# A change to a kernel

A Trainium2 kernel in raw Bass. Each change is traced through the code before it is run; then its result is given, and at the end why.

## The inputs

From the reference program:

~~~python
kernel_name = 'mk_macaron_d1_jaxref_r8_57dfd8'
~~~

The reference program's inputs, by name, type and shape:

~~~text
L0_attn_hidden_states: float32 [4, 1024, 128]
L0_attn_Wq: float32 [128, 128]
L0_attn_bq: float32 [128]
L0_attn_Wk: float32 [128, 128]
L0_attn_bk: float32 [128]
L0_attn_Wv: float32 [128, 128]
L0_attn_bv: float32 [128]
L0_attn_Wo: float32 [128, 128]
L0_attn_bo: float32 [128]
L0_ffn_gate_w: float32 [8, 128]
L0_ffn_w_gate: float32 [8, 512, 128]
L0_ffn_w_up: float32 [8, 512, 128]
L0_ffn_w_down: float32 [8, 128, 512]
~~~

## The kernel

This version passes the check below. Parts that the changes do not touch are left out, as marked.

~~~python
import numpy as np
import concourse.bass as bass
from concourse import mybir
from concourse.alu_op_type import AluOpType as ALU
from contextlib import ExitStack
F32 = mybir.dt.float32
BF16 = mybir.dt.bfloat16
I32 = mybir.dt.int32
ACT = mybir.ActivationFunctionType
AX = mybir.AxisListType
B, N, D = 4, 1024, 128
E, I = 8, 512
CAP = N // E * 2
H, HD = 16, 8
P = 128
CH = N // P
T = B * CH
# ... lines 18 to 20 left out
HT = HB * CH
ROWS_H = HB * E
EPS = 1e-5
SCALE = float(HD) ** -0.5
G = 4
NQ = B * G
ROUNDS = 10
NF = 11 + ROUNDS
NIT = 4 * E
RUN = 2 * E
EARLY = 12
TURN = 46
ROWS = 51
LD = 16 * 19
SEARCH = (0, 1, 2, 3, 4, 5, 16, 17, 18, 19, 20, 21)
def tables():
    place = {}
    for n in range(NF):
        place[divmod(4 + n, 4)] = ("f", 1, n)
    place[8, 0] = ("s", 0)
# ... lines 41 to 49 stand in the diff
    late[32 * (NQ - 2) + 54] = ("p", 2, 0)
    late[32 * (NQ - 2) + 63] = ("p", 2, 1)
    order = [("f", 0, n) for n in range(NF)]
    order += [place[at] for at in sorted(place) if at[0] < RUN]
    order += [late[at] for at in sorted(late)]
    order += [place[at] for at in sorted(place) if at[0] >= RUN]
    side = {key: i for i, key in enumerate(order)}
    behind = {(8, 1): ("p", 0, 0), (8, 4): ("p", 0, 1), (12, 1): ("p", 1, 0), (12, 4): ("p", 1, 1)}
    ring, m = {}, 0
    for q in range(NQ):
        for a in range(32):
# ... lines 61 to 66 left out
    for u, at in ((4, 22), (5, 28), (6, 32), (7, 37)):
        for i in range(4):
            window[divmod(at + i, 32)] = ("PR", u, i)
    win = {window[at]: i for i, at in enumerate(sorted(window))}
    return place, late, side, behind, ring, m, window, win
def program(nc, t, x1, out, zd, qk, vp, md, ud, dd, rd):
    ctx = ExitStack()
    with ctx:
        def sb(name, shape, dt):
            return ctx.enter_context(nc.sbuf_tensor(name, shape, dt))
        def pb(name, shape, dt=F32):
            return ctx.enter_context(nc.psum_tensor(name, shape, dt))
        def sem(name):
            return ctx.enter_context(nc.semaphore(name))
        place, late, side, behind, ring, RINGS, window, win = tables()
        X = sb("X", [P, T, D], F32)
# ... lines 83 to 85 left out
        Z = sb("Z", [P, HT, D], F32)
# ... lines 87 to 137 left out
        half = sb("half", [P, CH, ROWS_H], F32)
# ... lines 139 to 145 left out
        xg = [sb(f"xg{i}", [P, HB * SH, D], F32) for i in range(2)]
        wg = [sb(f"wg{i}", [P, I], F32) for i in range(2)]
        wu = [sb(f"wu{i}", [P, I], F32) for i in range(2)]
        wd = [sb(f"wd{i}", [P, IC, D], F32) for i in range(2)]
        turn = sb("turn", [P, P], F32)
        cos = sb("cos", [P, N], F32)
        sin = sb("sin", [P, N], F32)
        wq = sb("wq", [P, 2, D], F32)
        wqT = sb("wqT", [P, 2, D], F32)
        wr = sb("wr", [P, 2, D], F32)
        bq = sb("bq", [P, 2], F32)
        br = sb("br", [P, 2], F32)
        wv = sb("wv", [P, D], F32)
        bvc = sb("bvc", [P, 1], F32)
        bvb = sb("bvb", [P, D], F32)
        wo = sb("wo", [P, D], F32)
        bo = sb("bo", [P, D], F32)
# ... lines 163 to 171 left out
        U = [sb(f"U{i}", [P, N], F32) for i in range(3)]
        mx2 = sb("mx2", [P, 3, 4, CH, 2], F32)
        mx = sb("mx", [P, 4, CH], F32)
        onesm = sb("onesm", [P, 4, CH], F32)
        mres = sb("mres", [P, 4, CH], F32)
        mparts = sb("mparts", [P, 4, 3, CH], BF16)
        mT = sb("mT", [96, P], BF16)
        scr = sb("scr", [P, 4, N], F32)
        num, den = scr[:, 0:2, :], scr[:, 2:4, :]
        room = onehot[:, :, :, :].rearrange("p b c s -> p (b c s)").bitcast(F32).rearrange("p (i n) -> p i n", i=2)
        pairs = {4: (scr[:, 0, :], scr[:, 2, :]), 5: (scr[:, 1, :], scr[:, 3, :]), 6: (room[:, 0, :], room[:, 1, :]),
                 7: (U[1][:, :], U[2][:, :])}
# ... lines 184 to 190 stand in the diff
        sg = Pt[:, 1, 0, :].rearrange("p (i n) -> p i n", i=2)
        hid = [Pt[:, 2 + i, :, :].rearrange("p a (b n) -> p (a b) n", b=2) for i in range(2)]
        pS = pb("pS", [P, 3, 512])
        pA = [pb(f"pA{i}", [P, 2, 512]) for i in range(2)]
        pO = pb("pO", [P, 512])
        pG = [pS[:, 0, :], pS[:, 1, :]]
        pU = [pS[:, 2, :], pO[:, :]]
        pI, pT = pA[0][:, 0, :], pA[0][:, 1, :]
        sidebank, pY = pA[1][:, 0, :], pA[1][:, 1, :]
        last_bank = [pY, pT, pI, sidebank]
        s_early = sem("early")
        s_const = sem("const")
        s_aconst = sem("aconst")
        s_x = [sem(f"x{b}") for b in range(B)]
# ... lines 205 to 211 left out
        s_zst = sem("zst")
# ... lines 213 to 245 left out
        s_scat = [sem(f"scat{b}") for b in range(B)]
# ... lines 247 to 266 left out
        s_rows = sem("rows")
        s_mt = sem("mt")
        s_mT = sem("mT")
        s_md = sem("md")
        s_mrow = [sem(f"mrow{i}") for i in range(3)]
        s_S = sem("S")
        s_exp = sem("exp")
        s_pv = sem("pv")
        s_U = sem("U")
        s_ust = [sem(f"ust{i}") for i in range(3)]
        s_nd = [sem(f"nd{i}") for i in range(2)]
# ... lines 278 to 283 stand in the diff
        def by_batch(a):
            return a.rearrange("(b c p) d -> b p c d", c=CH, p=P)
        def bank_of_use(key):
            return pA[ring[key] % 2][:, 0, :] if key in ring else sidebank
        def written(key):
            return (s_A, ring[key] + 1) if key in ring else (s_side, side[key] + 1)
        def was_read(key):
            return (s_Ar, ring[key] + 3) if key in ring else (s_room, side[key] + 1)
        def signal_read(key):
            return s_Ar if key in ring else s_room
# ... lines 294 to 300 stand in the diff
                return s_lsub, b + 1
            if i // B == 1:
                return (s_side, side["s", 1 + g] + 1) if b < 2 else (s_win, win["T", g] + 1)
            return written(("f", i // 2 if i < B else i // 2 - 2, g))
        def batches(j):
            h = j // E % 2
            return 2 * h, 2 * h + 1
        def adds_before(j):
            return 256 * (j // RUN) + 32 * (j % E)
        def bank_of(k, n):
            return (65 * k + n + (n >= TURN)) % 3
        block = ctx.enter_context(nc.Block())
        @block.sync
        def _(sp):
            x_in, x2_out = by_batch(t["x"]), by_batch(out)
            x1_in, zd_out = [[by_batch(a)[b] for a in halves_of for b in range(HB)] for halves_of in (x1, zd)]
            def load_x(b, a):
                sp.dma_start(X[:, b * CH:(b + 1) * CH, :], a[b]).then_inc(s_x[b], 16)
# ... lines 319 to 325 left out
            def store_z(i):
                sp.wait_ge(s_zlo, i + 1)
                sp.wait_ge(s_zhi, i + 1)
                sp.dma_start(zd_out[i % B], Z[:, i % 2 * CH:(i % 2 + 1) * CH, :]).then_inc(s_zst, 16)
# ... lines 330 to 346 left out
            for a, b in ((turn[:, :], t["turn"]), (wqT[:, :, :], t["wqkT"]), (wq[:, :, :], t["wqk"]), (bq[:, :], t["bqk"]),
                         (wv[:, :], t["wv"]), (wo[:, :], t["wo"]), (bvc[:, :], t["bv"]),
                         (bo[:, :], t["bo"].partition_broadcast(P)), (cos[:, :], t["cos"]), (sin[:, :], t["sin"])):
# ... lines 350 to 352 left out
            def store_parts(u):
                b, op = u // 2, u % 2
                sp.wait_ge(s_parts, u + 1)
                for g in range(G):
                    for r in range(2):
                        sp.dma_start(qk[op, b * G + g, r].rearrange("k p n -> p k n"),
                                     parts[32 * g + 16 * r:32 * g + 16 * r + 16, u % 2, :, :]).then_inc(s_partst[u % 2], 16)
            def store_values(b):
# ... lines 361 to 364 left out
                sp.dma_start(vp[b * G:(b + 1) * G].rearrange("g p f -> p g f"),
                             vst.rearrange("p g c h k -> p g (c h k)")).then_inc(s_vst, 16)
            def load(q):
# ... lines 368 to 373 left out
                if q == 2:
                    sp.wait_ge(s_vst, 16 * B)
                    sp.wait_ge(s_rows, 8)
                if q == G:
                    for i in range(2):
                        sp.wait_ge(s_partst[i], 128 * B)
                for op, dst, blocks in ((0, Qst[k], ((0, 0, 3), (3, 0, 2), (5, 0, 1))),
                                        (1, Kst[k], ((0, 0, 1), (1, 0, 1), (2, 0, 1), (3, 1, 1), (4, 1, 1), (5, 2, 1)))):
                    for r in range(2):
                        rows = qk[op][:, r].rearrange("q k (d j) n -> q (k d) (j n)", j=2)[q]
                        for block, part, n in blocks:
                            sp.dma_start(dst[64 * r + 8 * block:64 * r + 8 * (block + n), :, :].rearrange("p j n -> p (j n)"),
                                         rows[8 * part:8 * (part + n), :]).then_inc(s_ld[k], 16)
# ... lines 387 to 395 left out
            def store(q):
                k = q % 3
                sp.wait_ge(s_U, 2 * q + 3)
                for h in range(4):
                    sp.dma_start(ud[q, h], U[k][32 * h:32 * h + 8, :]).then_inc(s_ust[k], 16)
                    sp.dma_start(dd[q, h:h + 1], U[k][32 * h + 8:32 * h + 9, :]).then_inc(s_ust[k], 16)
            def load_results(b):
                end = min(G * (b + 1), NQ - 1)
                for k in range(3):
                    sp.wait_ge(s_ust[k], 16 + 128 * len(range(k, end, 3)))
                if b >= 2:
# ... lines 407 to 432 stand in the diff
            for j in range(2, 11):
                load_weights(j)
            for b in range(2):
                sp.wait_ge(s_scat[b], 256)
                load_x(b, x1_in)
            for j in range(11, 15):
                load_weights(j)
            store_values(0)
            store_parts(0)
            load_weights(15)
# ... lines 443 to 448 left out
            for b in range(2, B):
# ... lines 450 to 460 left out
            for q in range(1, NQ):
                store(q - 1)
                if q in (6, 10, 14):
                    load_inverse(q // 4 - 1)
                if q + 2 < NQ:
# ... lines 466 to 469 left out
                if q == 3:
                    sp.wait_ge(s_roped, 8)
                    sp.dma_start(cos[:, :], t["gate"].rearrange("e d -> (e d)").partition_broadcast(P)).then_inc(s_gate_rows, 16)
                if q == 13:
                    store_z(8)
                    store_z(9)
                if q + 1 < NQ:
                    maxima(q + 1)
                if q in (4, 8, 12):
                    load_results(q // 4 - 1)
                if q in (5, 9, 13):
                    store_inverse(q // 4 - 1)
                if q == 9:
                    write_out(0)
# ... lines 484 to 492 stand in the diff
            store_z(11)
            for j in range(19, NIT):
                load_weights(j)
        @block.gpsimd
        def _(pool):
            GP = nc.gpsimd
            GP.memset(ones[:, :], 1.0).then_inc(s_fill, 1)
            GP.memset(halves[:, :, :], 0.5).then_inc(s_fill, 1)
            rows = [(vst, 1.0), (onesm[:, :, :], 1.0)]
            for i in range(2):
                rows += [(Kst[i][64 * r + 32:64 * r + 64, :, :], -1.0) for r in range(2)]
            for n, (a, value) in enumerate(rows):
                GP.memset(a, value).then_inc(s_rows, 1)
                pool.wait_ge(s_rows, n + 1)
            def gather(j):
                p = j % 2
                if j % E == 0:
                    pool.wait_ge(s_zst, 32 * (j // E + 1))
# ... lines 511 to 518 left out
            def scatter(j):
                acc = x1[j // E] if j < RUN else out
                rows = idxo if j >= NIT - E else idx
                if j == 0:
                    pool.wait_ge(s_copy, 32)
                for k in range(HB * SH):
# ... lines 525 to 535 left out
                    pool.indirect_dma_start(
                        acc, bass.IndirectOffsetOnAxis(rows[j % 6][:, k:k + 1], 0),
                        ye[j % 2][:, k, :], None, compute_op=ALU.add
                    ).then_inc(s_scat[batches(j)[k // SH]], 16)
            def gains(hh):
# ... lines 541 to 547 left out
                GP.tensor_tensor(half[:, :, :], affc[:, :, :], halves[:, :, :], ALU.mult).then_inc(s_vals, 1)
                pool.wait_ge(s_vals, n + 1)
                GP.tensor_copy(v[:, :, 2], flat(half)).then_inc(s_vals, 1)
                pool.wait_ge(s_vals, n + 2)
                GP.tensor_tensor(flat(res[0]), flat(half), v[:, :, 2], ALU.subtract).then_inc(s_vals, 1)
# ... lines 553 to 566 left out
            def product(u, i):
                a = pairs[u][i]
                pool.wait_ge(s_winr, win["PR", u, 2 * i + 1] + 1)
                GP.tensor_tensor(a, a, (cos, sin)[i][:, :], ALU.mult).then_inc(s_mul, 1)
# ... lines 571 to 584 left out
            def add_bias(b):
                pool.wait_ge(s_zhi, B + b + 1)
                for n in range(b * CH, (b + 1) * CH):
                    last = GP.tensor_tensor(X[:, n, :], X[:, n, :], bo[:, :], ALU.add)
                last.then_inc(s_xb, 1)
            chain = [0]
            def link(ins):
                chain[0] += 1
                ins.then_inc(s_gp, 1)
                pool.wait_ge(s_gp, chain[0])
            def fold(result, a):
                width = a.shape[-1]
                while width > 2:
                    width //= 2
# ... lines 599 to 611 stand in the diff
                link(GP.tensor_scalar(xmean[:, :], xsum[:, :], 1.0 / D, None, ALU.mult))
                link(GP.tensor_tensor(z, x, wide(xmean), ALU.subtract))
# ... lines 614 to 619 stand in the diff
                    link(GP.tensor_tensor(error[:, :], error[:, :], xvar[:, :], ALU.mult))
                    link(GP.tensor_scalar(error[:, :], error[:, :], -0.5, 1.5, ALU.mult, ALU.add))
                    link(GP.tensor_tensor(guess[:, :], guess[:, :], error[:, :], ALU.mult))
                for part, sem in ((slice(0, 4), s_zlo), (slice(4, 8), s_zhi)):
# ... lines 624 to 629 stand in the diff
                for e in experts:
                    for i in range(2):
                        last = GP.tensor_tensor(both[:, i, :, :], z, gate_rows[:, e + i, :].unsqueeze(1).to_broadcast([P, CH, D]),
                                                ALU.mult)
                    link(last)
                    fold(scores[:, b, e:e + 2, :], both)
            def below_largest(b):
                ts = slice(b * CH, (b + 1) * CH)
                by_token = scores[:, b, :, :].rearrange("p e t -> p t e")
                pool.wait_ge(s_lmax, 1)
                GP.tensor_tensor(lsub[:, ts, :], by_token, lmax[:, ts].unsqueeze(2).to_broadcast([P, CH, E]),
                                 ALU.subtract).then_inc(s_lsub, 1)
            def affinities():
                pool.wait_ge(s_lexp, 3)
                link(GP.tensor_tensor(lsub[:, :, 0:E // 2], lexp[:, :, 0:E // 2], lexp[:, :, E // 2:E], ALU.add))
# ... lines 645 to 647 left out
                for b in range(HB):
                    ts = slice(b * CH, (b + 1) * CH)
# ... lines 650 to 653 left out
                for b in range(HB):
                    ts = slice(b * CH, (b + 1) * CH)
# ... lines 656 to 663 left out
            GP.tensor_tensor(bvb[:, :], ones[:, :], bvc[:, 0:1].to_broadcast([P, D]), ALU.mult).then_inc(s_bvb, 1)
# ... lines 665 to 688 left out
            pool.wait_ge(s_vst, 16 * B)
# ... lines 690 to 700 left out
            def context(b):
                pool.wait_ge(s_nd[b % 2], 32 * (b // 2 + 1))
                pool.wait_ge(s_den[b % 2], 256 * (b // 2 + 1))
                GP.tensor_tensor(num[:, b % 2, :], num[:, b % 2, :], den[:, b % 2, :], ALU.mult).then_inc(s_ctx, 1)
            for q in range(1, NQ):
                if q in (7, 11, 15):
                    context(q // 4 - 1)
# ... lines 708 to 712 left out
                if q <= B:
                    add_bias(q - 1)
                if q == 8:
                    normalise(8)
# ... lines 717 to 720 left out
                if q == 11:
                    normalise(9)
                if q == 12:
                    logits(1, (0, 2))
                if q == 13:
                    logits(1, (4, 6))
                    pool.sem_inc(s_logits, 1)
                    below_largest(0)
                    below_largest(1)
                if q == 14:
                    affinities()
                    gains(2)
# ... lines 733 to 740 stand in the diff
                    gains(3)
            scatter(NIT - 1)
            for b in range(B):
                pool.wait_ge(s_scat[b], 512)
        @block.scalar
        def _(act):
            S = nc.scalar
            def deviation(i):
                act.wait_ge(s_ve, nth(i))
                S.activation(sd[:, tiles(i)], veps[:, tiles(i)], ACT.Sqrt).then_inc(s_sd, 1)
            def normalise(i, first=0, end=CH):
                act.wait_ge(s_shift, nth(i))
                if i >= 2 and not first:
                    act.wait_ge(*turned(i - 2))
                    if i in (2, 3, 4, 5, 10, 11):
                        act.wait_ge(s_zst, 32 * min(i // 2, 3))
                for n in range(first, end):
                    r = i % B * CH + n
                    last = S.activation(Z[:, i % 2 * CH + n, :], X[:, r, :], ACT.Identity, bias=shift[:, r:r + 1], scale=rstd[:, r:r + 1])
                    if n == CH // 2 - 1:
                        last.then_inc(s_zlo, 1)
                if end == CH:
                    last.then_inc(s_zhi, 1)
# ... lines 764 to 774 left out
            def values_out(u, bank):
# ... lines 776 to 779 left out
                for g in range(G):
# ... lines 781 to 801 left out
            def between(it, k):
                key = place.get((it, k))
# ... lines 804 to 807 left out
                if (it, k) == (0, 1):
                    deviation(2)
                    deviation(3)
                if (it, k) == (0, 3):
                    normalise(2, 0, 4)
                if (it, k) == (0, 4):
                    normalise(2, 4)
                if (it, k) == (1, 0):
                    normalise(3, 0, 4)
                if (it, k) == (1, 1):
                    normalise(3, 4)
                if (it, k) == (10, 3):
                    deviation(4)
                    deviation(5)
                if (it, k) == (10, 4):
                    normalise(4, 0, 4)
                if (it, k) == (11, 0):
                    normalise(4, 4)
                if (it, k) == (11, 1):
                    normalise(5, 0, 4)
                if (it, k) == (11, 2):
                    normalise(5, 4)
                if (it, k) == (13, 1):
                    middle(0)
# ... lines 832 to 846 stand in the diff
                if j % RUN >= 2:
                    for b in batches(j - 2):
                        act.wait_ge(s_scat[b], adds_before(j - 2) + 32)
                for k in range(HB * SH):
                    last = S.activation(ye[j % 2][:, k, :], pY[:, k * D:(k + 1) * D], ACT.Copy, scale=gain[j % 6][:, k:k + 1])
                last.then_inc(s_ye, 1)
            def turn_tokens(j):
                act.wait_ge(s_xtr, j + 1)
                if j >= 2:
                    act.wait_ge(s_up, 4 * (j - 1))
                S.activation(xt[:, j % 2, :], pT, ACT.Copy).then_inc(s_xt, 1)
# ... lines 858 to 877 left out
            deviation(0)
            normalise(0, 4)
            deviation(1)
            normalise(1, 4)
# ... lines 882 to 908 left out
            deviation(6)
            deviation(7)
            act.wait_ge(s_sd, 8)
            S.activation(warm[:, :], sd[:, 0:8], ACT.Exp)
            normalise(6)
            turned_half(0)
            turned_half(1)
            normalise(7)
# ... lines 917 to 942 left out
            def result(q, half):
                k = q % 3
                act.wait_ge(s_pv, 16 * q + 8 * half + 12)
                act.wait_ge(s_ust[k], 128 * (q // 3) + 16)
                S.activation(U[k][:, half * 512:(half + 1) * 512], pO[:, :], ACT.Copy).then_inc(s_U, 1)
            def group(q):
                k = q % 3
                for s in range(16):
                    for j in range(2):
# ... lines 952 to 960 left out
                        if 4 * s + 2 * j + 2 == TURN and q + 1 < NQ:
# ... lines 962 to 976 left out
            for q in range(NQ):
                group(q)
            act.wait_ge(s_pv, 16 * NQ + 1)
            turn_tokens(RUN)
            result(NQ - 1, 1)
# ... lines 982 to 986 left out
        def _(pe):
# ... lines 988 to 998 left out
            def front(hh, n):
                bank, sem = open_bank(("f", hh, n))
                i = 2 * hh + (n // 2 if n < 4 else 0) + (4 if hh >= 2 else 0)
                if n < 4:
                    pe.wait_ge((s_zlo, s_zhi)[n % 2], i + 1)
                    for k in range(4):
                        last = M.transpose(bank[:, k * P:(k + 1) * P], Z[:, 4 * n + k, :], ident[:, :])
# ... lines 1006 to 1036 left out
            def project_values(u, bank):
                b, op = u // 2, u % 2
                for k in range(4):
                    c = b % 2 * CH + 4 * op + k
                    last = M.matmul(bank[:, k * D:(k + 1) * D], ZT[:, c * P:(c + 1) * P], wv[:, :], start=True, stop=True)
                return last
            def setup(m):
                bank, sem = open_bank(("s", m))
                if m == 0:
                    pe.wait_ge(s_aconst, 16 * 10)
                    pe.wait_ge(s_bvb, 1)
                    for op in range(2):
                        M.matmul(bank[:, op * D:(op + 1) * D], wqT[:, op, :], turn[:, :], start=True, stop=True)
                    M.matmul(bank[:, 256:258], turn[:, :], bq[:, :], start=True, stop=True)
                    last = M.matmul(bank[:, 384:512], bvb[:, :], wo[:, :], start=True, stop=True)
                elif m < 5:
                    pe.wait_ge((s_zhi, s_zlo)[m % 2], 4 + (m - 1) // 2 + 1)
                    for k in range(4):
                        last = M.transpose(bank[:, k * P:(k + 1) * P], Z[:, 4 * (m - 1) + k, :], ident[:, :])
                else:
                    u, i = divmod(m - 5, 5)
# ... lines 1058 to 1064 left out
            def project_out(b, g):
                bank, sem = open_bank(("p", b, g))
                pe.wait_ge(s_ctx, b + 1 if b < 3 else b + 1 + g)
                for k in range(4):
                    last = M.matmul(bank[:, k * D:(k + 1) * D], num[:, b % 2, (4 * g + k) * P:(4 * g + k + 1) * P], wo[:, :],
# ... lines 1070 to 1078 left out
            def between(it, k):
                if (it, k) in place:
                    use(place[it, k])
# ... lines 1082 to 1110 left out
            def down(j, ks):
# ... lines 1112 to 1116 left out
                for k in ks:
                    for i in range(IC):
                        last = M.matmul(pY[:, k * D:(k + 1) * D], hid[p][:, i, k * P:(k + 1) * P], wd[p][:, i, :],
# ... lines 1120 to 1122 left out
            def last_down(j):
# ... lines 1124 to 1127 left out
                pe.wait_ge(*was_read(("s", 24) if j < RUN else ("f", 3, NF - 1)))
                for i in range(IC):
                    pe.wait_ge(s_hid, 4 * j + i + 1)
                    for k in range(4):
                        last = M.matmul(last_bank[k][:, 0:D], hid[p][:, i, k * P:(k + 1) * P], wd[p][:, i, :],
# ... lines 1133 to 1135 left out
            def expert(it):
# ... lines 1137 to 1139 left out
                if it == RUN:
                    pe.wait_ge(s_U, 2 * NQ + 1)
# ... lines 1142 to 1162 left out
            for n in range(8, NF):
# ... lines 1164 to 1169 left out
            def piece(q, a):
                k, j, c, half = q % 3, a // 16, (a // 2) % 8, a % 2
                pe.wait_ge(s_Ar, ring[q, a] + 1)
                for r in range(2):
                    last = M.matmul(pA[ring[q, a] % 2][:, r, :], Qst[k][64 * r:64 * r + 48, j, c * P:(c + 1) * P],
                                    Kst[k][64 * r:64 * r + 48, j, half * 512:(half + 1) * 512], start=True, stop=True)
# ... lines 1176 to 1182 left out
            def window_use(key):
# ... lines 1184 to 1187 left out
                if key[0] == "T":
                    g = key[1]
                    pe.wait_ge((s_zlo, s_zhi)[g % 2], 7 + g // 2)
                    for k in range(4):
                        last = M.transpose(bank[:, k * P:(k + 1) * P], Z[:, 4 * g + k, :], ident[:, :])
# ... lines 1193 to 1224 left out
            def values(q, s, a):
# ... lines 1226 to 1230 left out
                cols = slice(256 * a, 256 * a + 256)
                for h in range(4):
                    last = M.matmul(pO[32 * h:32 * h + 16, cols], Vst[k][:, s % 8, h, :],
# ... lines 1234 to 1238 left out
            def group(q):
                k = q % 3
                pe.wait_ge(s_mrow[k], 32 * (q // 3) + 32)
                ahead = [(q + 1, a) for a in range(EARLY, 32)] if q + 1 < NQ else []
                if q + 2 < NQ:
                    ahead += [(q + 2, a) for a in range(EARLY)]
                for s in range(16):
# ... lines 1246 to 1248 left out
                    for j in range(2):
# ... lines 1250 to 1255 left out
                        if n + 2 == TURN and q + 1 < NQ:
# ... lines 1257 to 1264 left out
                        at = 32 * q + 2 * s + j
                        if at in late:
                            if late[at] == ("f", 2, 5):
                                pe.wait_ge(s_Ar, RINGS + 2)
                            use(late[at])
                        if at == 32 * (NQ - 2) + 57:
                            compact(RUN)
                        if at == 32 * (NQ - 2) + 61:
                            compact(RUN + 1)
            for q in range(NQ):
                group(q)
            for s in (14, 15):
                for a in range(2):
                    values(NQ - 1, s, a)
                if s == 14:
                    turn_tokens(RUN)
            pe.wait_ge(s_exp, 64 * NQ + 2)
# ... lines 1282 to 1284 left out
        def _(dve):
# ... lines 1286 to 1291 left out
            def link(ins):
                dve.wait_ge(s_dve, mark(ins))
            def moments(i):
                if i < B:
                    dve.wait_ge(s_x[i], 16)
                elif i < 2 * B:
                    dve.wait_ge(s_x[i % B], 32)
                else:
                    dve.wait_ge(*was_read(("p", i % B, 1)))
                ts = range(i % B * CH, (i % B + 1) * CH)
                for n in ts:
                    last = V.bn_stats(stats[:, n % CH, :], X[:, n, :])
                link(last)
                for n in ts:
                    last = V.bn_aggr(mv[:, n, :], stats[:, n % CH, :])
                link(last)
                V.tensor_scalar(veps[:, tiles(i)], mv[:, tiles(i), 1], EPS, None, ALU.add).then_inc(s_ve, 1)
            def scale_and_shift(i):
                dve.wait_ge(s_sd, nth(i))
                link(V.reciprocal(rstd[:, tiles(i)], sd[:, tiles(i)]))
                V.scalar_tensor_tensor(shift[:, tiles(i)], mv[:, tiles(i), 0], -1.0, rstd[:, tiles(i)], ALU.mult, ALU.mult).then_inc(s_shift, 1)
            def compare(r, candidate):
                scan = mark(V.tensor_scalar(ge[:, :], affT[:, :], candidate.bitcast(F32), None, ALU.is_ge, ALU.add,
                                            accum_out=count[:, :]))
                if r:
                    link(V.tensor_tensor(thr[:, :], thr[:, :], step[:, :], ALU.bitwise_or))
                dve.wait_ge(s_dve, scan)
                V.tensor_scalar(passed[:, :], count[:, :], float(CAP), None, ALU.is_ge).then_inc(s_cnt, 1)
                if r + 1 < ROUNDS:
                    link(V.tensor_tensor(thrlow[:, :], thr[:, :], digits[:, r + 1:r + 2], ALU.bitwise_or))
            def front(hh, n):
# ... lines 1323 to 1327 left out
                if n == 4:
                    logits = bank[:, 0:HT * E].rearrange("p (t e) -> p t e", e=E)
                    link(V.reduce_max(lmax[:, :], logits, AX.X))
# ... lines 1331 to 1340 left out
                elif n < 8 + ROUNDS:
# ... lines 1342 to 1344 left out
                    if r + 1 < ROUNDS:
                        link(V.tensor_tensor(cand[:, :], thrlow[:, :], step[:, :], ALU.bitwise_or))
                        compare(r + 1, cand[:, :])
                    else:
                        link(V.tensor_tensor(thr[:, :], thr[:, :], step[:, :], ALU.bitwise_or))
                        at = thr[:, :].bitcast(F32)
                        V.tensor_scalar(gt[:, :], affE[:, :], at, None, ALU.is_gt, ALU.add, accum_out=cgt[:, :])
                        V.tensor_scalar(eq[:, :], affE[:, :], at, None, ALU.is_equal, ALU.add, accum_out=ceq[:, :]).then_inc(s_cnt, 1)
                elif n == 8 + ROUNDS:
# ... lines 1354 to 1356 left out
                    link(V.tensor_tensor_scan(eqrank[:, :], ones[:, :], eq[:, :], eqoff[:, :], ALU.mult, ALU.add))
                    link(V.scalar_tensor_tensor(seleq[:, :], eqrank[:, :], need[:, :], eq[:, :], ALU.is_le, ALU.mult))
                    V.scalar_tensor_tensor(sel[:, :], gt[:, :], 1.0, seleq[:, :], ALU.mult, ALU.add,
                                           accum_out=csel[:, :]).then_inc(s_cnt, 1)
                elif n == 9 + ROUNDS:
                    V.tensor_copy(seloff[:, :], bank[:, 0:1]).then_inc(signal_read(key), 1)
                    dve.wait_ge(*was_read(key))
                    link(V.tensor_tensor_scan(rank[:, :], ones[:, :], sel[:, :], seloff[:, :], ALU.mult, ALU.add))
# ... lines 1365 to 1369 left out
            def affinities(hh):
                dve.wait_ge(s_lexp, hh + 1)
                link(V.reduce_sum(lsum[:, :], lexp[:, :, :], AX.X))
                link(V.reciprocal(lrec[:, :], lsum[:, :]))
                link(V.memset(thr[:, :], 0))
                for b in range(HB):
                    ts = slice(b * CH, (b + 1) * CH)
# ... lines 1377 to 1380 left out
                for b in range(HB):
                    ts = slice(b * CH, (b + 1) * CH)
# ... lines 1383 to 1392 left out
            def pick(j):
# ... lines 1394 to 1399 left out
                V.reduce_sum(gain[r][:, :], picked[:, :, 2:5], AX.X)
                V.reduce_sum(row[:, :], picked[:, :, 0:2], AX.X).then_inc(s_row, 1)
# ... lines 1402 to 1405 left out
            def outputs(j):
# ... lines 1407 to 1410 left out
                for k in range(HB * SH):
                    last = V.tensor_scalar(ye[j % 2][:, k, :], pY[:, k * D:(k + 1) * D], gain[j % 6][:, k:k + 1], None, ALU.mult)
                last.then_inc(s_ye, 1)
            def last_outputs(j):
                for b in batches(j - 2):
                    dve.wait_ge(s_scat[b], adds_before(j - 2) + 32)
                for k in range(HB * SH):
                    dve.wait_ge(*((s_part, 3 * (j // RUN) + k + 1) if k < 3 else (s_down, j + 1)))
                    V.tensor_scalar(ye[j % 2][:, k, :], last_bank[k][:, 0:D], gain[j % 6][:, k:k + 1], None,
# ... lines 1420 to 1427 left out
            def setup(m):
                key = ("s", m)
                if m == 0:
                    dve.wait_ge(*written(key))
                    V.tensor_copy(wr[:, :, :].rearrange("p o d -> p (o d)"), sidebank[:, 0:2 * D])
# ... lines 1433 to 1438 left out
                u, i = divmod(m - 5, 5)
                op, a = u % 2, i % 2
                cols = slice(a * 512, (a + 1) * 512)
# ... lines 1442 to 1446 left out
                bias, angle = ((bq, cos), (br, sin))[i // 2]
                V.scalar_tensor_tensor(scr[:, 2 * (i // 2) + u % 2, cols], sidebank, bias[:, op:op + 1], angle[:, cols],
# ... lines 1449 to 1453 left out
                dve.wait_ge(s_hi, u + 1)
                V.tensor_tensor(scr[:, 2 + u % 2, :], scr[:, u % 2, :], parts[:, u % 2, 0, :], ALU.subtract).then_inc(s_rest, 1)
            def lowest(u):
                dve.wait_ge(s_mid, u + 1)
                V.tensor_tensor(parts[:, u % 2, 2, :], scr[:, 2 + u % 2, :], parts[:, u % 2, 1, :], ALU.subtract).then_inc(s_parts, 1)
            def add_products(u):
                V.tensor_tensor(scr[:, u % 2, :], scr[:, u % 2, :], scr[:, 2 + u % 2, :], ALU.add).then_inc(s_roped, 1)
            def add_to_x(b, g):
                key = ("p", b, g)
                dve.wait_ge(*written(key))
# ... lines 1464 to 1472 stand in the diff
            def use(key):
                if key[0] == "f":
                    front(key[1], key[2])
                elif key[0] == "s":
                    setup(key[1])
                else:
# ... lines 1479 to 1485 stand in the diff
                    scale_and_shift(3)
                if (it, k) == (6, 0):
                    all_onehots(8)
                if (it, k) == (10, 0):
                    moments(4)
                if (it, k) == (10, 2):
                    moments(5)
                if (it, k) == (10, 4):
                    scale_and_shift(4)
                    scale_and_shift(5)
                if (it, k) == (13, 0):
                    rest(0)
                if (it, k) == (13, 2):
                    lowest(0)
                if (it, k) == (14, 0):
# ... lines 1501 to 1521 stand in the diff
                first = it in (0, RUN)
                quarters = it + 3 < end and it + 3 not in (8, 24)
                hidden(it, 0)
                between(it, 0)
                if not first and it + 2 < end and it + 2 not in (8, 24):
                    onehots(it + 2, 3)
                hidden(it, 1)
                between(it, 1)
                if not first and it - 1 not in SEARCH:
                    outputs(it - 1)
                if it + 2 < end:
# ... lines 1533 to 1552 left out
            moments(0)
            scale_and_shift(0)
            for n in range(4):
                last = V.tensor_scalar(Z[:, n, :], X[:, n, :], mv[:, n, 0:1], rstd[:, n:n + 1], ALU.subtract, ALU.mult)
            last.then_inc(s_zlo, 1)
            moments(1)
            scale_and_shift(1)
            for n in range(CH, CH + 4):
                last = V.tensor_scalar(Z[:, n, :], X[:, n, :], mv[:, n, 0:1], rstd[:, n:n + 1], ALU.subtract, ALU.mult)
            last.then_inc(s_zlo, 1)
            dve.wait_ge(s_fill, 2)
            for n in range(NF):
                front(0, n)
            first_experts(0)
            moments(2)
            moments(3)
# ... lines 1569 to 1571 left out
            def piece(q, a):
                k, j, c, half = q % 3, a // 16, (a // 2) % 8, a % 2
                dve.wait_ge(s_A, ring[q, a] + 1)
                V.reduce_max(mx2[:, k, 2 * j:2 * j + 2, c, half], pA[ring[q, a] % 2][:, :, :], AX.X).then_inc(s_Ar, 1)
# ... lines 1576 to 1579 left out
            def among(q, a):
                if (q, a) in behind:
                    use(behind[q, a])
                if (q, a) == (0, 12):
                    moments(6)
                if (q, a) == (0, 13):
                    moments(7)
                if (q, a) == (0, 14):
                    scale_and_shift(6)
                if (q, a) == (0, 15):
                    scale_and_shift(7)
                if q in (6, 10, 14) and a == 12:
                    b = q // 4 - 1
                    dve.wait_ge(s_nd[b % 2], 32 * (b // 2 + 1))
                    V.reciprocal(dens[:, :], dens[:, :]).then_inc(s_inv, 1)
                if (q, a) == (14, 27):
                    dve.wait_ge(s_logits, 1)
                    V.reduce_max(lmax[:, :].rearrange("p (b t) -> p b t", b=HB), scores[:, :, :, :].rearrange("p b e t -> p b t e"),
                                 AX.X).then_inc(s_lmax, 1)
                if (q, a) == (15, 6):
                    dve.wait_ge(s_lsum, 1)
                    V.memset(thr[:, :], 0)
                    V.reciprocal(lrec[:, :], lsum[:, :]).then_inc(s_lrec, 1)
            dve.nop().then_inc(s_Ar, 2)
            for q in range(NQ):
                for a in range(32):
                    piece(q, a)
                    among(q, a)
                largest(q)
            for at in sorted(late):
                if late[at][0] == "f":
                    use(late[at])
            all_onehots(RUN)
# ... lines 1613 to 1621 stand in the diff
            last_outputs(NIT - 1)
def constants():
    bf = mybir.dt.np(BF16)
    p = np.arange(P)
    row, eighth = p % ROWS_H, p // ROWS_H
    same = row[:, None] == row[None, :]
    token = np.zeros((P, CH, HB, E, 5), np.float32)
    token[..., 0] = p[:, None, None, None]
    token[..., 1] = (np.arange(CH) * P)[None, :, None, None] + (np.arange(HB) * N)[None, None, :, None]
    digits = (np.minimum(eighth, 6) + 1)[:, None] << (3 * np.arange(ROUNDS)[::-1])[None, :]
    n = np.arange(N)
    angle = np.stack([n // 256, n % 256 // 16, n % 16]).astype(np.float32)
    shape = (H // 4, 2, HD, 2, N)
    cos, sin, turn = np.ones(shape, np.float32), np.zeros(shape, np.float32), np.zeros((P, P), np.float32)
    for k in range(3):
        cos[:, :, 2 * k:2 * k + 2] = np.cos(angle[k])
        sin[:, :, 2 * k:2 * k + 2] = np.sin(angle[k])
# ... lines 1639 to 1641 left out
    return {
# ... lines 1643 to 1645 left out
        "sin": sin.reshape(P, N),
# ... lines 1647 to 1656 left out
def kernel(**inputs):
# ... lines 1658 to 1660 left out
    arrays = {
        "x": inputs["L0_attn_hidden_states"].reshape(B * N, D),
# ... lines 1663 to 1671 left out
        "bv": inputs["L0_attn_bv"].reshape(D, 1),
# ... lines 1673 to 1677 left out
    t = {n: nc.dram_tensor(f"{n}_dram", a.shape, mybir.dt.from_np(a.dtype), kind="ExternalInput").ap()
         for n, a in arrays.items()}
    out = nc.dram_tensor("out_dram", (B * N, D), F32, kind="ExternalOutput").ap()
    def scratch(name, shape, dt=F32):
        return nc.dram_tensor(name, shape, dt).ap()
    program(nc, t, [scratch(f"x1{h}", (HB * N, D)) for h in range(2)], out, [scratch(f"zd{h}", (HB * N, D)) for h in range(2)],
            scratch("qk", (2, 4 * B, 2, 3, 16, N), BF16), scratch("vp", (4 * B, P, CH * 64)),
            scratch("md", (96, P), BF16), scratch("ud", (4 * B, 4, HD, N)), scratch("dd", (4 * B, 4, N)), scratch("rd", (2, 16, N)))
    r = run_bass_kernel_spmd(nc, [{f"{n}_dram": a for n, a in arrays.items()}], core_ids=[0])
    return r.results[0]["out_dram"].reshape(B, N, D)
~~~

## The check

Each version is built for the chip and then run in the instruction-level simulator with its race detector on. The run must end, and the outputs must be finite and agree with the reference within bounds. A version can fail by a data race, a semaphore race, a deadlock, NaN or inf, wrong values, a read of memory that it has not written, or a refusal by the build. The simulator fills memory that was never written with NaN and refuses most reads of bytes that still belong to an earlier tile.

## Change 1, to the kernel above

~~~diff
--- before.py
+++ after.py
@@ -41,9 +41,10 @@
     place[11, 0], place[11, 1], place[11, 3], place[11, 4] = [("s", m) for m in range(1, 5)]
     for m in range(5, 25):
         place[divmod(55 + m, 5)] = ("s", m)
-    place[16, 4], place[17, 0] = ("p", 3, 0), ("p", 3, 1)
-    for n in range(NF):
-        place[divmod(89 + n, 5)] = ("f", 3, n)
+    place[16, 2], place[16, 4] = ("p", 3, 0), ("p", 3, 1)
+    for n, at in enumerate([(17, 3), (17, 4), (18, 0), (18, 1), (18, 2), (18, 4)] + [(19, k) for k in range(5)] +
+                           [(it, k) for it in (20, 21) for k in range(4)] + [(22, 0), (22, 1)]):
+        place[at] = ("f", 3, n)
     late = {}
     for n, at in zip(range(5, NF), (20, 21, 23) + tuple(range(26, 47, 2)) + (49, 52)):
         late[32 * (NQ - 2) + at] = ("f", 2, n)
@@ -184,7 +185,8 @@
         dens = sb("dens", [P, P], F32)
         gate_rows = cos[:, :].rearrange("p (e d) -> p e d", d=D)
         both = room[:, :, :].rearrange("p i (t d) -> p i t d", d=D)
-        terms = both[:, 0, :, :]
+        terms = sin[:, :].rearrange("p (t d) -> p t d", d=D)
+        tail = [sb(f"tail{i}", [16, P], F32) for i in range(2)]
         xt = Pt[:, 0, 0, :].rearrange("p (i n) -> p i n", i=2)
         ye = Pt[:, 0, 1, :].rearrange("p (k d) -> p k d", d=D)
         ye = [ye[:, 0:4, :], ye[:, 4:8, :]]
@@ -278,6 +280,11 @@
         s_inv = sem("inv")
         s_rd = sem("rd")
         s_den = [sem(f"den{i}") for i in range(2)]
+        s_tail = sem("tail")
+        s_tailinv = sem("tailinv")
+        s_taild = sem("taild")
+        s_tailnum = [sem(f"tailnum{i}") for i in range(2)]
+        s_tailden = [sem(f"tailden{i}") for i in range(2)]
         s_ctx = sem("ctx")
         s_xb = sem("xb")
         s_out = [sem(f"out{b}") for b in range(B)]
@@ -294,7 +301,7 @@
         def tiles(i):
             return slice(i % B * CH, (i % B + 1) * CH)
         def nth(i):
-            return i + 1 if i < 2 * B else i - 1
+            return i + 1 if i < 2 * B else i - 2
         def turned(i):
             b, g = i % B, 2 * (i % 2) + 1
             if i in (2 * B, 2 * B + 1):
@@ -407,26 +414,35 @@
                     sp.wait_ge(*written(("p", b - 2, 1)))
                 sp.dma_start(num[0:32 * (end - G * b), b % 2, :],
                              ud[b * G:end].rearrange("q h d n -> (q h d) n")).then_inc(s_nd[b % 2], 16)
-                if b < B - 1:
-                    sp.dma_start(dens[:, :], dd[b * G:end].rearrange("q h (s n) -> (q h s) n", n=P)).then_inc(s_nd[b % 2], 16)
-                else:
-                    rows = dd[b * G:end].rearrange("q h n -> (q h) n")
-                    for r in range(4 * (end - G * b)):
-                        sp.dma_start(den[8 * r:8 * r + 8, b % 2, :], rows[r].partition_broadcast(8)).then_inc(s_nd[b % 2], 16)
+                sp.dma_start(dens[0:32 * (end - G * b), :],
+                             dd[b * G:end].rearrange("q h (s n) -> (q h s) n", n=P)).then_inc(s_nd[b % 2], 16)
             def store_inverse(b):
                 sp.wait_ge(s_inv, b + 1)
-                sp.dma_start(rd[b % 2].rearrange("r (s n) -> (r s) n", n=P), dens[:, :]).then_inc(s_rd, 16)
+                rows = 16 if b < B - 1 else 12
+                sp.dma_start(rd[b % 2, 0:rows].rearrange("r (s n) -> (r s) n", n=P), dens[0:8 * rows, :]).then_inc(s_rd, 16)
             def load_inverse(b):
                 sp.wait_ge(s_rd, 16 * b + 16)
-                for r in range(16):
+                for r in range(16 if b < B - 1 else 12):
                     sp.dma_start(den[8 * r:8 * r + 8, b % 2, :], rd[b % 2, r].partition_broadcast(8)).then_inc(s_den[b % 2], 16)
             def last_group(half):
                 cols = slice(half * 512, (half + 1) * 512)
                 sp.wait_ge(s_U, 2 * NQ + half)
-                for a, kind in ((num, 0), (den, 1)):
-                    for h in range(4):
-                        sp.dma_start(a[96 + 8 * h:104 + 8 * h, 1, cols],
-                                     U[(NQ - 1) % 3][32 * h + 8 * kind:32 * h + 8 * kind + 8, cols]).then_inc(s_nd[1 - half], 16)
+                for h in range(4):
+                    sp.dma_start(tail[half][4 * h:4 * h + 4, :],
+                                 U[(NQ - 1) % 3][32 * h + 8:32 * h + 9, cols]).then_inc(s_tail, 16)
+                for h in range(4):
+                    sp.dma_start(num[96 + 8 * h:104 + 8 * h, 1, cols], U[(NQ - 1) % 3][32 * h:32 * h + 8, cols]).then_inc(s_tailnum[half], 16)
+            tail_rows = dd[NQ - 1].rearrange("h n -> (h n)").rearrange("(i r n) -> i r n", i=2, n=P)
+            def store_tail(half):
+                sp.wait_ge(s_tailinv, half + 1)
+                sp.dma_start(tail_rows[half], tail[half][:, :]).then_inc(s_taild, 16)
+            def load_tail(half):
+                cols = slice(half * 512, (half + 1) * 512)
+                sp.wait_ge(s_taild, 16 * half + 16)
+                for h in range(4):
+                    sp.dma_start(den[96 + 8 * h:104 + 8 * h, 1, cols],
+                                 tail_rows[half].rearrange("r n -> (r n)")[512 * h:512 * h + 512].partition_broadcast(8)
+                                 ).then_inc(s_tailden[half], 16)
             def write_out(b):
                 sp.wait_ge(*was_read(("p", b, 1)))
                 sp.dma_start(x2_out[b], X[:, b * CH:(b + 1) * CH, :]).then_inc(s_out[b], 16)
@@ -484,9 +500,15 @@
                 if q == 13:
                     write_out(1)
             load_results(B - 1)
+            last_group(0)
+            store_inverse(B - 1)
+            store_tail(0)
+            load_inverse(B - 1)
+            load_tail(0)
+            last_group(1)
+            store_tail(1)
+            load_tail(1)
             write_out(2)
-            last_group(0)
-            last_group(1)
             write_out(3)
             load_weights(18)
             store_z(10)
@@ -599,13 +621,13 @@
                     low, high = a[..., 0:width], a[..., width:2 * width]
                     link(GP.tensor_tensor(low, low, high, ALU.add))
                 link(GP.tensor_tensor(result, a[..., 0], a[..., 1], ALU.add))
-            def normalise(i):
+            def normalise_sums(i):
                 b = i % B
-                x, z = X[:, tiles(i), :], Z[:, b * CH:(b + 1) * CH, :]
+                x, z = X[:, tiles(i), :], Z[:, i % 2 * CH:(i % 2 + 1) * CH, :]
                 wide = lambda a: a[:, :].unsqueeze(2).to_broadcast([P, CH, D])
                 pool.wait_ge(*was_read(("p", b, 1)))
                 pool.wait_ge(*turned(i - 2))
-                pool.wait_ge(s_zst, 64)
+                pool.wait_ge(s_zst, 64 if i < 10 else 96)
                 pool.wait_ge(s_parts, 8)
                 link(GP.tensor_tensor(terms[:, :, 0:D // 2], x[:, :, 0:D // 2], x[:, :, D // 2:D], ALU.add))
                 fold(xsum[:, :], terms[:, :, 0:D // 2])
@@ -614,6 +636,8 @@
                 link(GP.tensor_tensor(terms, z, z, ALU.mult))
                 fold(xsum[:, :], terms)
                 link(GP.tensor_scalar(xvar[:, :], xsum[:, :], 1.0 / D, EPS, ALU.mult, ALU.add))
+            def normalise_rows(i):
+                z = Z[:, i % 2 * CH:(i % 2 + 1) * CH, :]
                 link(GP.tensor_scalar(guess[:, :].bitcast(I32), xvar[:, :].bitcast(I32), -0.5, 1597463007.0, ALU.mult, ALU.add))
                 for n in range(4):
                     link(GP.tensor_tensor(error[:, :], guess[:, :], guess[:, :], ALU.mult))
@@ -624,6 +648,9 @@
                     GP.tensor_tensor(z[:, part, :], z[:, part, :], guess[:, part].unsqueeze(2).to_broadcast([P, 4, D]),
                                      ALU.mult).then_inc(sem, 1)
                     pool.wait_ge(sem, i + 1)
+            def normalise(i):
+                normalise_sums(i)
+                normalise_rows(i)
             def logits(b, experts):
                 z = Z[:, b * CH:(b + 1) * CH, :]
                 pool.wait_ge(s_gate_rows, 16)
@@ -733,8 +760,12 @@
             gather(RUN)
             gather(RUN + 1)
             for it in range(RUN, NIT):
+                if it == RUN:
+                    normalise_sums(10)
                 if it + 2 < NIT:
                     gather(it + 2)
+                if it == RUN:
+                    normalise_rows(10)
                 if it > RUN:
                     scatter(it - 1)
                 if it == 19:
@@ -832,15 +863,10 @@
                 if (it, k) == (14, 1):
                     middle(1)
                 if (it, k) == (17, 1):
-                    deviation(10)
                     deviation(11)
                 if (it, k) == (17, 3):
-                    normalise(10, 0, 4)
+                    normalise(11, 0, 4)
                 if (it, k) == (17, 4):
-                    normalise(10, 4)
-                if (it, k) == (18, 0):
-                    normalise(11, 0, 4)
-                if (it, k) == (18, 1):
                     normalise(11, 4)
             def outputs(j):
                 act.wait_ge(s_down, j + 1)
@@ -1464,9 +1490,9 @@
                 dve.wait_ge(s_xb, b + 1)
                 xs = X[:, b * CH + 4 * g:b * CH + 4 * g + 4, :]
                 V.tensor_tensor(xs, xs, bank_of_use(key).rearrange("p (k d) -> p k d", k=4), ALU.add).then_inc(signal_read(key), 1)
-            def invert(b, n):
-                cols = slice(n * P, (n + 1) * P)
-                return V.reciprocal(den[:, b % 2, cols], den[:, b % 2, cols])
+            def invert_tail(half):
+                dve.wait_ge(s_tail, 64 * half + 64)
+                V.reciprocal(tail[half][:, :], tail[half][:, :]).then_inc(s_tailinv, 1)
             def context(b, half):
                 cols = slice(half * 512, (half + 1) * 512)
                 V.tensor_tensor(num[:, b % 2, cols], num[:, b % 2, cols], den[:, b % 2, cols], ALU.mult).then_inc(s_ctx, 1)
@@ -1479,7 +1505,7 @@
                     add_to_x(key[1], key[2])
             def between(it, k):
                 key = place.get((it, k))
-                if key:
+                if key and key != ("p", 3, 1):
                     use(key)
                 if (it, k) == (0, 2):
                     scale_and_shift(2)
@@ -1501,21 +1527,23 @@
                     rest(1)
                 if (it, k) == (14, 2):
                     lowest(1)
-                if it == 16 and k < 4:
-                    if k == 0:
-                        dve.wait_ge(s_nd[1], 32 + 208 + 128)
-                    if k == 2:
-                        dve.wait_ge(s_nd[0], 192)
-                    invert(3, 2 * k)
-                    link(invert(3, 2 * k + 1))
-                    if k % 2:
-                        context(3, k // 2)
+                if (it, k) == (16, 0):
+                    invert_tail(1)
+                if (it, k) == (16, 1):
+                    dve.wait_ge(s_tailnum[0], 64)
+                    dve.wait_ge(s_den[1], 256 + 192)
+                    dve.wait_ge(s_tailden[0], 64)
+                    context(3, 0)
+                if (it, k) == (16, 3):
+                    dve.wait_ge(s_tailnum[1], 64)
+                    dve.wait_ge(s_tailden[1], 64)
+                    context(3, 1)
                 if (it, k) == (17, 0):
+                    add_to_x(3, 1)
                     moments(11)
                 if (it, k) == (17, 2):
-                    scale_and_shift(10)
                     scale_and_shift(11)
-                if (it, k) == (21, 4):
+                if (it, k) == (22, 1):
                     all_onehots(24)
             def expert(it):
                 end = RUN if it < RUN else NIT
@@ -1613,9 +1641,11 @@
             pick(RUN)
             use(("p", 2, 0))
             all_onehots(RUN + 1)
+            dve.wait_ge(s_nd[1], 64)
+            V.reciprocal(dens[0:96, :], dens[0:96, :]).then_inc(s_inv, 1)
+            invert_tail(0)
             pick(RUN + 1)
             use(("p", 2, 1))
-            moments(10)
             all_onehots(RUN + 2)
             for it in range(RUN, NIT):
                 expert(it)
~~~

### Trace

1. Hunks in order.
- `place`: p(3,0) moves to (16,2), p(3,1) to (16,4); the 21 f(3,n) slots run (17,3) to (22,1).
- `terms` moves from `room` to `sin`; `tail[0..1]` [16,128] fp32 are new.
- Seven semaphores are added.
- `nth` subtracts 2 for late i.
- SP: `dens` for batch 3 takes 96 rows; `store_inverse` and `load_inverse` take 12 rows; `last_group`, `store_tail` and `load_tail` go through `dd[15]`. SP's tail order changes.
- Pool: `normalise` is split, Z is indexed by i%2, and stage 10 runs at it 16.
- ACT: stage 10 goes, stage 11 moves to (17,1), (17,3), (17,4).
- DVE: `invert_tail`, new waits at it 16, p(3,1) deferred to (17,0), `moments(10)` removed, `all_onehots(24)` at (22,1).

2. Slot count: 6 + 5 + 8 + 2 = 21 = NF. `side` is built from sorted `place`, so its numbers follow: p(3,0), p(3,1), f(3,0) and on. DVE defers p(3,1) from (16,4) to (17,0), still before f(3,0) at (17,3), so `s_room` increments keep the order of `side`.

3. `nth`: stages 0 to 7 give `s_ve` = 8. Stages 8, 9 and now 10 run on Pool without it. `moments(11)` gives 9, and nth(11) = 9. `s_sd` and `s_shift` match in the same way. DVE (17,0) moments, ACT (17,1) deviation, DVE (17,2) scale, ACT (17,3) normalise: no cycle.

4. `terms` in `sin`: is `sin` still read? The readers are DVE `setup` and Pool `product(u, 1)`. `normalise_sums` keeps `pool.wait_ge(s_parts, 8)`, and all eight parts follow those reads. At it 16 the old place in `room` would overlap live `onehot`; `sin` does not. Closed.

5. Z for stage 10 is slot 0. `s_zst` reaches 64 after stages 0 to 3 and 96 after `store_z(8)` and `store_z(9)`, so the wait for 96 frees it. `turned(8)` gives `s_lsub` 1, after `logits` read slot 0. X of batch 2 is waited on by `was_read(("p", 2, 1))`. `write_out(2)` only reads X as well.

6. Batch 3 denominators. `load_results(3)` increments `s_nd[1]` from 32 to 64 (num, dens), and DVE waits for 64. `dens` was last read by `store_inverse(2)`, and `load_inverse(2)` waited for `s_rd` 48. DVE makes `s_inv` 4, as `store_inverse(3)` wants. Twelve DMAs take `s_den[1]` from 256 to 448 = 256 + 192. The operand `dens[0:96, :]` starts at partition 0. Old readers of `den[:, 1]` are covered: `load_results(3)` waits for written p(1,1), which follows `context(1)`.

7. Tail. `last_group(0)` adds 64 to `s_tail`; the second 64 is issued only after `load_tail(0)` has waited for `s_taild` 16, which follows `s_tailinv` 1 and `s_tail` 64. The two halves cannot be confused. `s_taild` is 16, then 32, with the second store issued after the first landed. Each half has its own `s_tailnum` and `s_tailden`, both 64.
`dd[15]` holds 4096 values = 2 x 16 x 128. The loop `store(q - 1)` stops at `store(14)`, and the `dens` load ends at 15 exclusive, so nobody else uses that row. Head h occupies rows 4h to 4h+3, flat 512h to 512h+512, as `load_tail` slices it. The source row U[32h+8] holds a denominator, as the `dd` store already assumes.

8. The `last_group` copy pairs a [4,128] destination with a [1,512] source. The element counts are equal. Does the builder demand equal shapes? The printed lines do not settle it, and the Trainium skill does not say; this stays a small risk.

9. Deadlock test. DVE: pick(16), p(2,0), onehots(17), wait `s_nd[1]` 64, `invert_tail(0)`. SP supplies these after `s_U` 31 and 32, which come from ACT results (14,1) and (15,0). PE's late p(2,1) needs p(2,0) read, which DVE did earlier. Then `last_group(1)` needs `s_U` 33 from ACT, after `turn_tokens(16)`; gather(16) needs only pick(16). DVE (16,0) waits for that tail; (16,1) sets `s_ctx` 4 for PE at (16,2); (16,3) sets 5 for (16,4). `write_out(3)` waits for DVE (17,0), before `load_weights(18)`, which it 18 needs. No cycle appears in the printed waits.

10. `all_onehots(24)` at (22,1) follows `use(("f",3,20))`, and outputs for 16 to 21 lie in `SEARCH`. The early `onehots(it+2, 3)` is excluded for 24. The exact place of pick(24) is left out, but (22,1) precedes the omitted tail of that iteration.

11. `s_zlo` and `s_zhi` now receive Pool's stage 10 and ACT's stage 11. Can ACT's increment arrive first and satisfy a wait for 11? ACT waits for `s_shift` 9, `turned(9)` = `s_lsub` 2 and `s_zst` 96; none of these follows `normalise_rows(10)`. Gather(18) is issued before the rows, so expert 17's tokens do not order it either.
The remaining path is f(3,0) at (17,3): PE waits for `s_zlo` 11 there, and f(3,1) at (17,4) waits for `s_zhi` 11. ACT's `between` reads `key = place.get((it, k))` before its list of stage calls. If ACT evacuates the transposes in those omitted lines, it first waits for PE's write, and PE's wait precedes ACT's increment. Low is paired with (17,3) and high with (17,4), exactly the slots where ACT increments each. The four lines after `key` are left out, so this stays open, with the slots consistent with that order.

12. PE f(3,2) at (18,0) waits for `s_zlo` 12, and f(3,3) at (18,1) for `s_zhi` 12; ACT has issued both halves by (17,4). `store_z(10)` and `store_z(11)` want 11 and 12, with all weights they precede needed later. Closed, given step 11.

13. Space grows by 1 KiB per partition for `tail`. The seven semaphores come against the 256 on the core, of which some are reserved; neither total can be formed from the printed lines.

14. No certain fault was found. The riskiest new access is ACT's increment of `s_zlo` at (17,3), closed only if ACT's omitted handling of f(3,0) sits before it; failing that, a semaphore race comes first. The shape in step 8 is second. The new data path is counted correctly throughout. The forecast is a pass with moderate confidence.

Verdict before the run: it passes the check (chance of passing: 64 in 100).

### Result

The version passed the check. It also gave the right result on a Trainium2 chip.

## Why change 1 passed

A near version failed with a semaphore race:

~~~text
SemaphoreRace: DVE (I-16741) waits for semaphore $192 nd1 >= 64, which can be met by SP (I-864) (incremented it to 48), SP (I-865) (incremented it to 64) and also by SP (I-873) (incremented it to 112), SP (I-874) (incremented it to 128): on hardware the wait may pass after either.
~~~

From that version to this one:

~~~diff
--- before.py
+++ after.py
@@ -284,4 +284,5 @@
         s_tailinv = sem("tailinv")
         s_taild = sem("taild")
+        s_tailnum = [sem(f"tailnum{i}") for i in range(2)]
         s_tailden = [sem(f"tailden{i}") for i in range(2)]
         s_ctx = sem("ctx")
@@ -431,5 +432,5 @@
                                  U[(NQ - 1) % 3][32 * h + 8:32 * h + 9, cols]).then_inc(s_tail, 16)
                 for h in range(4):
-                    sp.dma_start(num[96 + 8 * h:104 + 8 * h, 1, cols], U[(NQ - 1) % 3][32 * h:32 * h + 8, cols]).then_inc(s_nd[1 - half], 16)
+                    sp.dma_start(num[96 + 8 * h:104 + 8 * h, 1, cols], U[(NQ - 1) % 3][32 * h:32 * h + 8, cols]).then_inc(s_tailnum[half], 16)
             tail_rows = dd[NQ - 1].rearrange("h n -> (h n)").rearrange("(i r n) -> i r n", i=2, n=P)
             def store_tail(half):
@@ -1530,10 +1531,10 @@
                     invert_tail(1)
                 if (it, k) == (16, 1):
-                    dve.wait_ge(s_nd[1], 128)
+                    dve.wait_ge(s_tailnum[0], 64)
                     dve.wait_ge(s_den[1], 256 + 192)
                     dve.wait_ge(s_tailden[0], 64)
                     context(3, 0)
                 if (it, k) == (16, 3):
-                    dve.wait_ge(s_nd[0], 128)
+                    dve.wait_ge(s_tailnum[1], 64)
                     dve.wait_ge(s_tailden[1], 64)
                     context(3, 1)
~~~

The easiest place to break is the new wait `dve.wait_ge(s_nd[1], 64)`, which guards `V.reciprocal(dens[0:96, :], dens[0:96, :])`. `load_results(B - 1)` takes `s_nd[1]` from 32 to 64 with two DMAs, and `last_group(0)` follows on SP, held only by `s_U` at 32. Nothing makes it wait for that DVE wait to pass or for those loads to land.

In the near version the numerator copies of `last_group(0)` ended in `.then_inc(s_nd[1 - half], 16)`, so they raised the same semaphore by 64 more. The message lists exactly this: I-864 and I-865 reach 48 and 64 (likely the num and `dens` loads), and I-873 and I-874 reach 112 and 128 (likely the last two copies). The wait could pass on a copy's increments while `dens` was still in flight.

Here the copies end in `.then_inc(s_tailnum[half], 16)`, and the waits at (16,1) and (16,3) are `s_tailnum[0]` and `s_tailnum[1]` at 64. After the loads, nothing else raises `s_nd[1]`. The rule is in the message and in the Trainium skill's DMA page: two DMAs in flight on one semaphore can fill each other's count.

The original kernel shared `s_nd[1]` too, but its wait was for the full total, 32 + 208 + 128 = 368.

The trace in hindsight. The forecast was right. Step 7 decided it in passing: each half has its own `s_tailnum`. Step 6 counted the wait for 64 correctly but did not ask which later DMAs could raise `s_nd[1]`, so step 14 ranked another place as riskiest.

Step 9 is false in "gather(16) needs only pick(16)": `if j % E == 0` also makes it wait for `s_zst` at 32 * (16 // 8 + 1) = 96.

Step 8's shape doubt is settled: the build accepted the copy and the results were right. Step 11 rested on left-out lines; the run reported no race on `s_zlo` or `s_zhi`, without showing which line orders them. Step 10 left the place of pick(24) open, and step 13 could not form the totals; the build and the run passed both.

To carry over. When a change adds a wait at an intermediate count of a DMA semaphore, list every later DMA that raises that semaphore and can be issued both before the wait passes and before the DMAs that it counts have landed; give those DMAs their own semaphore or make the wait cover the full total.
